# Pacing of the edge-row gathers on the Pool queue, set separately for the two relational layers

A Trainium2 kernel in raw Bass, reviewed for correctness before it was run.

## The reference

~~~python
import numpy as np
import jax
import jax.numpy as jnp
def _softmax(x, axis=-1):
    return jax.nn.softmax(x, axis=axis)
def _gelu(x):
    return jax.nn.gelu(x, approximate=True)
def _silu(x):
    return jax.nn.silu(x)
def _sigmoid(x):
    return jax.nn.sigmoid(x)
def _layernorm(x, axis=-1, eps=1e-05):
    m = jnp.mean(x, axis=axis, keepdims=True)
    v = jnp.var(x, axis=axis, keepdims=True)
    return (x - m) / jnp.sqrt(v + eps)
def _scatter_add(tgt, idx, src, axis=0):
    return tgt.at[idx].add(src)
def _segment_sum(src, seg, n):
    return jax.ops.segment_sum(src, seg, n)
kernel_name = 'mk_gnn_preln_d2_gnn_r32_084715'
def setup_inputs(seed: int=0):
    np.random.seed(seed)
    _w = jnp.asarray
    def _rec_inputs():
        import jax
        import jax.numpy as jnp
        _gk = jax.random.key(seed)
        x = -0.000202 + 1 * jax.random.normal(jax.random.fold_in(_gk, 1), (3125, 128), jnp.float32)
        src = jax.random.randint(jax.random.fold_in(_gk, 2), (100000,), 0, 3125, jnp.int32)
        dst = jax.random.randint(jax.random.fold_in(_gk, 3), (100000,), 0, 3125, jnp.int32)
        _o = jnp.argsort(dst, stable=True)
        src = src[_o]
        dst = dst[_o]
        edge_type_200 = jax.random.randint(jax.random.fold_in(_gk, 13), (100000,), 0, 200, jnp.int32)
        edge_weight1 = jax.random.uniform(jax.random.fold_in(_gk, 14), (100000, 1), jnp.float32, 0.0, 0.999998)
        return (x, src, dst, edge_type_200, edge_weight1)
    x, src, dst, edge_type_200, edge_weight1 = _rec_inputs()
    def _L0_gnn_setup():
        import jax, jax.numpy as jnp
        import numpy as np
        N, E, H, O, R, B = (50000, 18750, 128, 128, 200, 8)
        def _rel_layer(h, src, dst, etype, norm, V, comp, loop_w, bias, activation):
            c = comp[etype]
            num_bases, out_dim = (V.shape[0], V.shape[2])
            m = jnp.zeros((src.shape[0], out_dim), h.dtype)
            for b in range(num_bases):
                xb = h @ V[b]
                m = m + c[:, b, None] * xb[src]
            m = m * norm
            agg = jax.ops.segment_sum(m, dst, num_segments=h.shape[0])
            out = agg + bias + h @ loop_w
            return jax.nn.relu(out) if activation else out
        key = jax.random.key(seed)
        ks = jax.random.split(key, 13)
        s = 1.0 / np.sqrt(H).astype(np.float32)
        sb = 1.0 / np.sqrt(B).astype(np.float32)
        return {'feats': jax.random.normal(ks[0], (N, H), jnp.float32), 'src': jax.random.randint(ks[1], (E,), 0, N, jnp.int32), 'dst': jax.random.randint(ks[2], (E,), 0, N, jnp.int32), 'etype': jax.random.randint(ks[3], (E,), 0, R, jnp.int32), 'norm': jax.random.uniform(ks[4], (E, 1), jnp.float32), 'V1': jax.random.normal(ks[5], (B, H, H), jnp.float32) * s, 'comp1': jax.random.normal(ks[6], (R, B), jnp.float32) * sb, 'loop1': jax.random.normal(ks[7], (H, H), jnp.float32) * s, 'bias1': jnp.zeros((H,), jnp.float32), 'V2': jax.random.normal(ks[8], (B, H, O), jnp.float32) * s, 'comp2': jax.random.normal(ks[9], (R, B), jnp.float32) * sb, 'loop2': jax.random.normal(ks[10], (H, O), jnp.float32) * s, 'bias2': jnp.zeros((O,), jnp.float32)}
    _L0_gnn_all = _L0_gnn_setup()
    _L0_gnn_in = {k: v for k, v in _L0_gnn_all.items() if k in ('V1', 'comp1', 'loop1', 'bias1', 'V2', 'comp2', 'loop2', 'bias2')}
    del _L0_gnn_all
    def _L1_gnn_setup():
        import jax, jax.numpy as jnp
        import numpy as np
        N_NODES = 3125
        N_EDGES = 50000
        IN_DIM = 128
        HID_DIM = 128
        def _gcn_norm(edge_index, num_nodes):
            loops = jnp.arange(num_nodes, dtype=edge_index.dtype)
            src = jnp.concatenate([edge_index[0], loops])
            dst = jnp.concatenate([edge_index[1], loops])
            deg = jax.ops.segment_sum(jnp.ones_like(dst, dtype=jnp.float32), dst, num_segments=num_nodes)
            dinv = jnp.where(deg > 0, jax.lax.rsqrt(deg), 0.0)
            norm = dinv[src] * dinv[dst]
            return (src, dst, norm)
        def _gcn_conv(x, W, b, src, dst, norm, num_nodes):
            h = x @ W
            msg = h[src] * norm[:, None]
            out = jax.ops.segment_sum(msg, dst, num_segments=num_nodes)
            return out + b
        key = jax.random.key(seed)
        k_x, k_e, k_w1, k_w2 = jax.random.split(key, 4)
        x = jax.random.normal(k_x, (N_NODES, IN_DIM), dtype=jnp.float32)
        edge_index = jax.random.randint(k_e, (2, N_EDGES), 0, N_NODES, dtype=jnp.int64)
        s1 = 1.0 / np.sqrt(IN_DIM)
        s2 = 1.0 / np.sqrt(HID_DIM)
        W1 = jax.random.uniform(k_w1, (IN_DIM, HID_DIM), jnp.float32, -s1, s1)
        b1 = jnp.zeros((HID_DIM,), jnp.float32)
        W2 = jax.random.uniform(k_w2, (HID_DIM, HID_DIM), jnp.float32, -s2, s2)
        b2 = jnp.zeros((HID_DIM,), jnp.float32)
        return {'x': x, 'edge_index': edge_index, 'W1': W1, 'b1': b1, 'W2': W2, 'b2': b2}
    _L1_gnn_all = _L1_gnn_setup()
    _L1_gnn_in = {k: v for k, v in _L1_gnn_all.items() if k in ('W1', 'b1', 'W2', 'b2')}
    del _L1_gnn_all
    return {'x': x, 'src': src, 'dst': dst, 'edge_type_200': edge_type_200, 'edge_weight1': edge_weight1, 'L0_gnn_V1': _L0_gnn_in['V1'], 'L0_gnn_comp1': _L0_gnn_in['comp1'], 'L0_gnn_loop1': _L0_gnn_in['loop1'], 'L0_gnn_bias1': _L0_gnn_in['bias1'], 'L0_gnn_V2': _L0_gnn_in['V2'], 'L0_gnn_comp2': _L0_gnn_in['comp2'], 'L0_gnn_loop2': _L0_gnn_in['loop2'], 'L0_gnn_bias2': _L0_gnn_in['bias2'], 'L1_gnn_W1': _L1_gnn_in['W1'], 'L1_gnn_b1': _L1_gnn_in['b1'], 'L1_gnn_W2': _L1_gnn_in['W2'], 'L1_gnn_b2': _L1_gnn_in['b2']}
def reference(x, src, dst, edge_type_200, edge_weight1, L0_gnn_V1, L0_gnn_comp1, L0_gnn_loop1, L0_gnn_bias1, L0_gnn_V2, L0_gnn_comp2, L0_gnn_loop2, L0_gnn_bias2, L1_gnn_W1, L1_gnn_b1, L1_gnn_W2, L1_gnn_b2):
    import jax
    import jax.numpy as jnp
    def _L0_gnn_ref(feats, src, dst, etype, norm, V1, comp1, loop1, bias1, V2, comp2, loop2, bias2):
        import jax, jax.numpy as jnp
        import numpy as np
        N, E, H, O, R, B = (50000, 18750, 128, 128, 200, 8)
        def _rel_layer(h, src, dst, etype, norm, V, comp, loop_w, bias, activation):
            c = comp[etype]
            num_bases, out_dim = (V.shape[0], V.shape[2])
            m = jnp.zeros((src.shape[0], out_dim), h.dtype)
            for b in range(num_bases):
                xb = h @ V[b]
                m = m + c[:, b, None] * xb[src]
            m = m * norm
            agg = jax.ops.segment_sum(m, dst, num_segments=h.shape[0])
            out = agg + bias + h @ loop_w
            return jax.nn.relu(out) if activation else out
        h = _rel_layer(feats, src, dst, etype, norm, V1, comp1, loop1, bias1, True)
        h = _rel_layer(h, src, dst, etype, norm, V2, comp2, loop2, bias2, False)
        return h
    def _L1_gnn_ref(x, edge_index, W1, b1, W2, b2):
        import jax, jax.numpy as jnp
        import numpy as np
        N_NODES = 3125
        N_EDGES = 50000
        IN_DIM = 128
        HID_DIM = 128
        def _gcn_norm(edge_index, num_nodes):
            loops = jnp.arange(num_nodes, dtype=edge_index.dtype)
            src = jnp.concatenate([edge_index[0], loops])
            dst = jnp.concatenate([edge_index[1], loops])
            deg = jax.ops.segment_sum(jnp.ones_like(dst, dtype=jnp.float32), dst, num_segments=num_nodes)
            dinv = jnp.where(deg > 0, jax.lax.rsqrt(deg), 0.0)
            norm = dinv[src] * dinv[dst]
            return (src, dst, norm)
        def _gcn_conv(x, W, b, src, dst, norm, num_nodes):
            h = x @ W
            msg = h[src] * norm[:, None]
            out = jax.ops.segment_sum(msg, dst, num_segments=num_nodes)
            return out + b
        n = x.shape[0]
        src, dst, norm = _gcn_norm(edge_index, n)
        h = _gcn_conv(x, W1, b1, src, dst, norm, n)
        h = jax.nn.relu(h)
        return _gcn_conv(h, W2, b2, src, dst, norm, n)
    edge_index = jnp.stack([src, dst])
    h = jnp.maximum(_layernorm(x, axis=-1), 0.0)
    x = x + _L0_gnn_ref(h, src, dst, edge_type_200, edge_weight1, L0_gnn_V1, L0_gnn_comp1, L0_gnn_loop1, L0_gnn_bias1, L0_gnn_V2, L0_gnn_comp2, L0_gnn_loop2, L0_gnn_bias2)
    h = jnp.maximum(_layernorm(x, axis=-1), 0.0)
    x = x + _L1_gnn_ref(h, edge_index, L1_gnn_W1, L1_gnn_b1, L1_gnn_W2, L1_gnn_b2)
    return x
_drawn_inputs = setup_inputs
def setup_inputs(seed=0):
    import zlib
    import numpy as np
    out = dict(_drawn_inputs(seed))
    spreads = {'L0_gnn_bias1': (0.0, 0.1),
     'L0_gnn_bias2': (0.0, 0.483),
     'L1_gnn_b1': (0.0, 0.8),
     'L1_gnn_b2': (0.0, 0.439)}
    factors = {'L1_gnn_W1': 5.214, 'L1_gnn_W2': 3.276}
    for name, (base, spread) in spreads.items():
        noise = np.random.default_rng([zlib.crc32(name.encode()), seed]).standard_normal(out[name].shape)
        drawn = base * np.exp(spread * noise) if base else spread * noise
        out[name] = jnp.asarray(drawn.astype(out[name].dtype))
    for name, factor in factors.items():
        out[name] = (out[name] * factor).astype(out[name].dtype)
    return out
~~~

## The kernel before

This version passed the check below.

Parts that the change does not touch are left out, as marked.

~~~python
from contextlib import ExitStack
import concourse.bass as bass
import numpy as np
from concourse import mybir
ALU = mybir.AluOpType
ACT = mybir.ActivationFunctionType
AX = mybir.AxisListType
F32, F16, BF16, I32, U8 = mybir.dt.float32, mybir.dt.float16, mybir.dt.bfloat16, mybir.dt.int32, mybir.dt.uint8
P = 128
N, D, E, R, NB = 3125, 128, 100000, 200, 8
GROUPS = -(-N // P)
LAST_ROWS = N - (GROUPS - 1) * P
TILES = 784
GATHERED = -(-E // P)
RAW = 7
XG = 5
QUAD = 4
QUADS = -(-GROUPS // QUAD)
PASS = 7
PASSES = 3
LAST_BLOCKS = GROUPS - PASSES * PASS
FIRST_EARLY = 10
STATIC = FIRST_EARLY + QUADS - 1
UNIT_AT = {(STATIC + i, 2): QUADS - 1 + i for i in range(6)}
UNIT_AT.update({at: QUADS + 5 + i for i, at in enumerate(((22, 1), (22, 2), (22, 3), (23, 0), (23, 1), (23, 2), (23, 3), (24, 0), (24, 1)))})
UNITS = PASSES * QUADS
EARLY_BIAS = 2
SLOTS = 5
CARRIED_SLABS, FIRST_CARRIED, CARRIED_BLOCKS = 2, 16, 24
FIRST_TILES = 16
CHUNK = 8
SLOTS_RING = 8
RING = SLOTS_RING * CHUNK
CHUNKS = TILES // CHUNK
CPG = 4
NODES = P // CPG
SRC_BLOCKS = GROUPS
TW = 7
MAX_AT = NODES - 1
CN = MAX_AT + TW
MARGIN = CN + 2
ZW = MARGIN + P + CN + 1
KEYS = SRC_BLOCKS * TW
HALF = CHUNK // 2
HALVES = CHUNKS * 2
HALF_MAX_AT = 13
HN = HALF_MAX_AT + TW
PE_ROW = CHUNK + 2
HALF_ROW = HALF + 1
WORDS, AT_BITS, EDGE_AT, HALF_BITS, HALF_EDGE_AT = 4, 5, 20, 4, 16
PICK_HALVES = ((0, 13), (13, 12))
PICK_SIXTHS = (((0, 5), (5, 9), (9, 13)), ((13, 17), (17, 21), (21, 25)))
PICKED = 22 * CPG
SOURCES = 4
SPLIT_GROUPS = 5
FIRST_PICK, END_PICK = CPG + 1, CHUNKS - 2
COEF_RING = 8
ET = 8
ET_CHUNKS = TILES // ET
RH = R // 2
TYPE_ROWS, TYPE_COLS = 125, E // 125
PAD_DST = 4000
EPS = 1e-5
# ... lines 64 to 78 left out
def semaphore(nc, t, ctx, name):
    if t.second_branch and t.numbers:
        return ctx.enter_context(nc.semaphore(name, num=t.numbers.pop()))
    made = ctx.enter_context(nc.semaphore(name))
# ... lines 83 to 91 left out
def prepare(nc, io, t):
    x, src, dst, norm = io["x"], io["src"], io["dst"], io["edge_weight1"]
    with ExitStack() as ctx:
        sb = lambda n, s, d: ctx.enter_context(nc.sbuf_tensor("pre_" + n, s, d))
        sem = lambda n: ctx.enter_context(nc.semaphore("pre_" + n))
# ... lines 97 to 115 left out
        ps = lambda n: ctx.enter_context(nc.psum_tensor("pre_" + n, [P, 512], F32))
# ... lines 117 to 377 left out
class Coefficients:
    def __init__(self, nc, io, t, ctx, name):
        self.nc, self.io, self.t = nc, io, t
        sem = lambda n: semaphore(nc, t, ctx, f"{name}_{n}")
        self.etype = ctx.enter_context(nc.sbuf_tensor(f"{name}_types", [RH, 2, ET * P], U8))
        self.onehot = ctx.enter_context(nc.sbuf_tensor(f"{name}_onehot", [RH, 2, 2, ET * P], BF16))
        self.ps = ctx.enter_context(nc.psum_tensor(f"{name}_ps", [P, 512], F32))
        self.etype_in = [sem(f"types_in{s}") for s in range(4)]
        self.summed, self.sum_ready = ctx.enter_context(nc.sbuf_tensor(f"{name}_summed", [P, ET, 2 * NB], F32)), sem("sum_ready")
# ... lines 387 to 392 left out
           .then_inc(self.etype_in[s], 16)
    def make_onehot(self, eng, m, quarter_m, s):
        after(eng, self.product_done, m - 1)
        eng.wait_ge(self.etype_in[s], (quarter_m + 1) * 16)
        for h in range(2):
            ins = self.nc.vector.tensor_scalar(self.onehot[:, s % 2, h, :], self.etype[:, s % 2, :], self.t.type_id[0:RH, h:h + 1],
                                               None, ALU.is_equal)
        ins.then_inc(self.onehot_ready, 1)
    def multiply(self, eng, m, s):
        after(eng, self.coef_ready, m)
        eng.wait_ge(self.onehot_ready, m + 1)
        for e in range(ET):
            for h in range(2):
                ins = self.nc.tensor.matmul(self.ps[:, e * 6 * NB:(e + 1) * 6 * NB], self.onehot[:, s, h, e * P:(e + 1) * P],
                                            flat(self.t.comp[:, h, :, :]), start=(h == 0), stop=(h == 1))
        ins.then_inc(self.product_done, 1)
    def scale(self, eng, m, slot=None):
        eng.wait_ge(self.product_done, m + 1)
        self.nc.vector.tensor_reduce(self.summed[:, :, :], self.ps[:, 0:ET * 6 * NB].rearrange("p (e c n) -> p e n c", c=3, n=2 * NB),
                                     AX.X, ALU.add).then_inc(self.sum_ready, 1)
        eng.wait_ge(self.sum_ready, m + 1)
        for l in range(2):
            into = self.t.coef[l][:, bass.ds(m * ET if l or slot is None else slot * ET, ET), :]
            ins = self.nc.vector.tensor_tensor(into,
                                               self.summed[:, :, :].rearrange("p e (l b) -> p l e b", l=2)[:, l, :, :],
                                               self.t.norm[:, bass.ds(m * ET, ET)].unsqueeze(2).to_broadcast([P, ET, NB]), ALU.mult)
        ins.then_inc(self.coef_ready, 1)
class Finish:
    def __init__(self, nc, t, ctx, name, layer, whole=True):
        self.nc, self.t, self.layer, self.in_chunks = nc, t, layer, not whole
        sb = lambda n, s, d: ctx.enter_context(nc.sbuf_tensor(f"{name}_{n}", s, d))
        sem = lambda n: semaphore(nc, t, ctx, f"{name}_{n}")
        self.sem_passed = sem("passed")
        self.ZT = sb("ZT", [P, NB, P], F32) if whole else None
        self.h_stage, self.hT = sb("h_stage", [P, P], F32), sb("hT", [P, P], F32)
        self.ps_h = ctx.enter_context(nc.psum_tensor(f"{name}_ps_h", [P, 512], F32))
        self.ps_o = self.ps_h[:, 3 * P:4 * P] if layer == 0 and not whole else ctx.enter_context(nc.psum_tensor(f"{name}_ps_o", [P, 512], F32))
        self.ps_last = self.ps_o
        self.staged, self.turned, self.hT_ready = sem("staged"), sem("turned"), sem("hT_ready")
        self.out_done, self.h_new, self.rows_out = sem("out_done"), sem("h_new"), sem("rows_out")
        if layer == 1:
            self.xs, self.r = (sb("xs", [P, P], F32), sb("r", [P, P], F32)) if whole else (t.norm[:, P:2 * P], t.norm[:, 2 * P:3 * P])
            self.hp = sb("hp", [P, P], F32) if whole else t.norm[:, 3 * P:4 * P]
            self.hn = sb("hn", [P, P], F32) if whole else t.norm[:, 4 * P:5 * P]
            self.parts, self.hnT = sb("parts", [P, 3, P], BF16), sb("hnT", [P, P], F32)
            self.stats, self.mv, self.roots = sb("stats", [P, 6], F32), sb("mv", [P, 2], F32), sb("roots", [P, 2], F32)
            self.xs_ready, self.xs_kept, self.var_ready, self.sd_ready = sem("xs_ready"), sem("xs_kept"), sem("var_ready"), sem("sd_ready")
            self.hn_ready, self.hn_turned, self.hnT_ready = sem("hn_ready"), sem("hn_turned"), sem("hnT_ready")
            self.w1_done, self.parts_ready, self.parts_kept = sem("w1_done"), sem("parts_ready"), sem("parts_kept")
            self.chain = sem("chain")
    def bank(self, g):
        return self.ps_last if is_group(g, GROUPS - 1) else self.ps_o
    def hold(self, act, sem, value):
        if isinstance(value, int) and value <= 0:
            return
        act.wait_ge(sem, value)
        act.sem_inc(self.sem_passed, 1)
    def act_stage(self, act, g):
        self.hold(act, self.turned, g)
        self.nc.scalar.activation(self.h_stage[:, :], one(self.t.H, g), ACT.Copy).then_inc(self.staged, 1)
    def act_hT(self, act, g):
        self.hold(act, self.out_done, g)
        self.hold(act, self.turned, g + 1)
        self.nc.scalar.activation(self.hT[:, :], self.ps_h[:, 0:P], ACT.Copy).then_inc(self.hT_ready, 1)
    def pe_turn(self, pe, g):
        after(pe, self.hT_ready, g)
        pe.wait_ge(self.staged, g + 1)
        self.nc.tensor.transpose(self.ps_h[:, 0:P], self.h_stage[:, :], self.t.ident[:, :]).then_inc(self.turned, 1)
    def pe_out(self, pe, g, ZT):
        t, m = self.t, self.nc.tensor
        if self.bank(g) is self.ps_o:
            after(pe, self.h_new if self.layer == 0 else self.parts_ready, g)
        pe.wait_ge(self.hT_ready, g + 1)
        for b in range(NB):
            m.matmul(self.bank(g)[:, 0:P], ZT[:, b, :], t.V[self.layer][:, b, :], start=(b == 0), stop=False)
        m.matmul(self.bank(g)[:, 0:P], self.hT[:, :], t.W[self.layer][:, :], start=False, stop=False)
        m.matmul(self.bank(g)[:, 0:P], t.ones[0:1, :], t.bias_row[self.layer][:, :], start=False, stop=True)\
         .then_inc(self.out_done, 1)
    def pe_out_last(self, pe, ZT, ready, count):
        t, m, bank, g = self.t, self.nc.tensor, self.bank(GROUPS - 1), GROUPS - 1
        pe.wait_ge(self.hT_ready, g + 1)
        m.matmul(bank[:, 0:P], self.hT[:, :], t.W[self.layer][:, :], start=True, stop=False)
        m.matmul(bank[:, 0:P], t.ones[0:1, :], t.bias_row[self.layer][:, :], start=False, stop=False)
        pe.wait_ge(ready, count)
        for b in range(NB):
            ins = m.matmul(bank[:, 0:P], ZT[:, b, :], t.V[self.layer][:, b, :], start=False, stop=(b == NB - 1))
        ins.then_inc(self.out_done, 1)
    def pe_turn_new(self, pe, g):
        pe.wait_ge(self.hn_ready, g + 1)
        self.nc.tensor.transpose(self.ps_h[:, P:2 * P], self.hn[:, :], self.t.ident[:, :]).then_inc(self.hn_turned, 1)
    def pe_w1(self, pe, g):
        pe.wait_ge(self.hnT_ready, g + 1)
        self.nc.tensor.matmul(self.bank(g)[:, P:2 * P], self.hnT[:, :], self.t.W[2][:, :], start=True, stop=True).then_inc(self.w1_done, 1)
    def act_relu(self, act, g, rows_dram):
        self.hold(act, self.out_done, g + 1)
        self.nc.scalar.activation(one(self.t.H, g), self.bank(g)[:, 0:P], ACT.Relu).then_inc(self.h_new, 1)
        self.hold(act, self.h_new, g + 1)
        act.dma_start(rows_dram[bass.ds(g * P, P), :], one(self.t.H, g)).then_inc(self.rows_out, 16)
    def act_x(self, act, g):
        self.hold(act, self.xs_ready, g + 1)
        self.nc.scalar.activation(one(self.t.X, g), self.xs[:, :], ACT.Copy).then_inc(self.xs_kept, 1)
        self.hold(act, self.var_ready, g + 1)
        self.nc.scalar.activation(self.roots[:, :], self.roots[:, :], ACT.Sqrt).then_inc(self.sd_ready, 1)
    def act_hnT(self, act, g):
        self.hold(act, self.w1_done, g)
        self.hold(act, self.hn_turned, g + 1)
        self.nc.scalar.activation(self.hnT[:, :], self.ps_h[:, P:2 * P], ACT.Copy).then_inc(self.hnT_ready, 1)
    def act_parts(self, act, g, rows_dram=None):
        t, s = self.t, self.nc.scalar
        self.hold(act, self.parts_ready, g + 1)
        if rows_dram is not None:
            s.activation(one(t.HP[0], g), self.hp[:, :], ACT.Copy).then_inc(self.parts_kept, 1)
        out = t.S[0][:, bass.ds(g, 1), :, :].rearrange("p a b c -> p (a b) c")
        s.activation(out, self.parts[:, :, :], ACT.Copy).then_inc(self.parts_kept, 1)
        if rows_dram is not None:
            self.hold(act, self.parts_kept, 2 * (g + 1))
            act.dma_start(rows_dram[bass.ds(g * P, P), :], one(t.HP[0], g)).then_inc(self.rows_out, 16)
    def dve_x(self, dve, g):
        t, v = self.t, self.nc.vector
        self.k = Chain(dve, self.chain, 8 * g)
        after(dve, self.xs_kept, g)
        dve.wait_ge(self.out_done, g + 1)
        v.tensor_tensor(self.xs[:, :], self.bank(g)[:, 0:P], one(t.X, g), ALU.add).then_inc(self.xs_ready, 1)
        dve.wait_ge(self.xs_ready, g + 1)
        self.k.link(v.bn_stats(self.stats[:, :], self.xs[:, :]))
        dve.sem_inc(self.sem_passed, 1)
        self.k.link(v.bn_aggr(self.mv[:, :], self.stats[:, :]))
        v.tensor_scalar(self.roots[:, 0:1], self.mv[:, 1:2], EPS, None, ALU.add)
        v.tensor_scalar(self.roots[:, 1:2], t.deg[:, bass.ds(g, 1)], 1.0, None, ALU.add).then_inc(self.var_ready, 1)
    def dve_norm(self, dve, g):
        t, v, k = self.t, self.nc.vector, self.k
        dve.wait_ge(self.sd_ready, g + 1)
        k.link(v.reciprocal(self.roots[:, :], self.roots[:, :]))
        v.tensor_scalar(t.dinv[:, bass.ds(g, 1)], self.roots[:, 1:2], 1.0, None, ALU.mult)
        k.link(v.tensor_scalar(self.r[:, :], self.xs[:, :], self.mv[:, 0:1], self.roots[:, 0:1], ALU.subtract, ALU.mult))
        v.tensor_scalar(self.hn[:, :], self.r[:, :], 0.0, None, ALU.max).then_inc(self.hn_ready, 1)
    def dve_parts(self, dve, g):
        t, v, k = self.t, self.nc.vector, Chain(dve, self.chain, 8 * g + 4)
        after(dve, self.parts_kept, g if self.in_chunks else 2 * g)
        dve.wait_ge(self.w1_done, g + 1)
        k.link(v.tensor_scalar(self.hp[:, :], self.bank(g)[:, P:2 * P], self.roots[:, 1:2], None, ALU.mult))
        split(v, k, self.hp, self.r, self.parts, self.parts_ready)
        assert self.k.count == 4 and k.count == 4
def split(v, k, whole, r, parts, done):
    k.link(v.tensor_scalar(parts[:, 0, :], whole[:, :], 1.0, None, ALU.mult))
    k.link(v.tensor_tensor(r[:, :], whole[:, :], parts[:, 0, :], ALU.subtract))
    k.link(v.tensor_scalar(parts[:, 1, :], r[:, :], 1.0, None, ALU.mult))
    v.tensor_tensor(parts[:, 2, :], r[:, :], parts[:, 1, :], ALU.subtract).then_inc(done, 1)
def relational_layer(nc, io, t, layer, rows_in, rows_out):
    name = f"rel{layer}"
    with ExitStack() as ctx:
        sb = lambda n, s, d: ctx.enter_context(nc.sbuf_tensor(f"{name}_{n}", s, d))
        sem = lambda n: semaphore(nc, t, ctx, f"{name}_{n}")
        ps = lambda n: ctx.enter_context(nc.psum_tensor(f"{name}_{n}", [P, 512], F32))
        idx = [sb(f"idx{i}", [P, n * CHUNK], I32) for i, n in enumerate((2, 2, 4))]
        C = [sb(f"C{i}", [P, CHUNK, NB, TW], F32) for i in range(2)]
        ZT = [sb(f"ZT{i}", [P, NB, ZW], F32) for i in range(2)]
        fin = Finish(nc, t, ctx, name, layer, whole=False)
        ps_z = [ps("ps_z0"), ps("ps_z1")]
        idx_ready = sem("idx_ready")
        ring_even, ring_odd = t.first_in if layer == 0 else (sem("ring_even"), sem("ring_odd"))
        consts_ready, match_ready, c_ready = sem("consts_ready"), sem("match_ready"), sem("c_ready")
        z_done, edges_done, zt_kept = sem("z_done"), sem("edges_done"), sem("zt_kept")
        passed = sem("waits_passed")
        ring = t.ring
        keys, nodes, lows = t.ps_c[:, 0:KEYS], t.ps_c[:, 0:TW], t.ps_c[:, 0:P]
        match = [t.ps_c[:, 256 + i * CHUNK * TW:256 + (i + 1) * CHUNK * TW].rearrange("p (i w) -> p i w", w=TW) for i in range(2)]
        node_ids = t.ps_c[:, 384:384 + SRC_BLOCKS]
        if layer == 0:
            M = [sb(f"M{i}", [P, CHUNK, KEYS], BF16) for i in range(2)]
            lo = [sb(f"lo{i}", [P, CHUNK, P], BF16) for i in range(2)]
            A = [sb(f"A{i}", [P, SRC_BLOCKS, ZW], F16) for i in range(2)]
            ps_a = [ps("ps_a0"), ps("ps_a1")]
            m_ready, m_free, a_done, a_kept = sem("m_ready"), sem("m_free"), sem("a_done"), sem("a_kept")
            deg_done, deg_kept, a_out = sem("deg_done"), sem("deg_kept"), sem("a_out")
            deg_sum, deg_summed = sb("deg_sum", [P, P], F32), sem("deg_summed")
            co = Coefficients(nc, io, t, ctx, name)
            sources, ps_p = 2, [ps("ps_p")]
        else:
            ps_early = t.carried[1]
            early_in, row_in = [sem(f"early_in{s}") for s in range(2)], sem("root_row_in")
            early_done, early_kept = sem("early_done"), sem("early_kept")
            root_row = sb("root_row", [P, QUAD * P], F32)
            roots, roots_t = t.norm[:, 5 * P:5 * P + GROUPS], t.norm[0:GROUPS, 0:P]
            plus_ready, root_ready, roots_turned, roots_kept, roots_out = (sem(n) for n in ("plus_ready", "root_ready", "roots_turned", "roots_kept", "roots_out"))
            sources, ps_p = SOURCES, [ps("ps_p0"), t.carried[0]]
            fin.ps_last = ps_p[PICKED % 2]
        src_row, pick = [sb(f"src_row{i}", [P, P], I32) for i in range(sources)], sb("pick", [P, SRC_BLOCKS, P], BF16)
        h_parts = sb("h_parts", [P, SRC_BLOCKS, 3, P], BF16)
        h_rest = t.dst[:, 0:SPLIT_GROUPS * P].rearrange("p (g n) -> p g n", n=P)
        src_in = [sem(f"src_row_in{i}") for i in range(sources)]
        split_chain, split_done = sem("split_chain"), sem("split_done")
        pick_ready, picked, row_ready = sem("pick_ready"), sem("picked"), sem("row_ready")
        block = ctx.enter_context(nc.Block())
        AHEAD = 6
        LEAD = 4
        def hold(eng, s, value):
            if isinstance(value, int) and value <= 0:
                return
            eng.wait_ge(s, value)
            eng.sem_inc(passed, 1)
        def groups(eng, body):
            for g in range(4):
                body(g, g % 2)
            ends = (FIRST_EARLY, STATIC) if layer else (GROUPS - 3,)
            for begin, end in zip((4,) + ends, ends):
                loop[0] = begin
                with eng.Fori(begin // 2, end // 2) as pair:
                    for parity in range(2):
                        body(pair * 2 + parity, parity)
            for g in range(ends[-1], GROUPS):
                body(g, g % 2)
        def chunks_of(g):
            return CHUNKS - (GROUPS - 1) * CPG if is_group(g, GROUPS - 1) else CPG
        def makes(g, j):
            return layer == 0 and not (isinstance(g, int) and g * CPG + j + AHEAD >= ET_CHUNKS)
        loop = [0]
        def unit_of(g, j):
            if layer == 0:
                return None
            if isinstance(g, int):
                return UNIT_AT.get((g, j))
            return g - FIRST_EARLY if loop[0] == FIRST_EARLY and j == 2 else None
        def blocks_of(u):
            first = u // QUADS * PASS if isinstance(u, int) else 0
            return first, first + PASS
        def bank(b, n):
            return b[:, 0:n * CN].rearrange("p (a n) -> p a n", n=CN)
        def half_bank(b):
            return b[:, 0:SRC_BLOCKS * HN].rearrange("p (a n) -> p a n", n=HN)
        def first_picks(c):
            return isinstance(c, int) and FIRST_PICK <= c < END_PICK and c % 2 == 1
        def number(g, j):
            return 2 * g - 2 + j // 2
        def gathers(s, late=False):
            return CHUNK if late else CHUNK - (1 if layer == 1 else s % 2)
        def landings(half, s, late=False):
            if layer == 1 and late:
                return PICKED // 2 * (gathers(s) * 16) + (half - PICKED // 2) * (CHUNK * 16)
            if layer == 0 and s % 2 == 1:
                return half * (CHUNK * 16) if isinstance(half, int) and half < 3 else half * (gathers(s) * 16) + 2 * 16
            return half * (gathers(s) * 16)
        @block.gpsimd
        def _(pool):
            g_ = nc.gpsimd
            def stage(which, c):
                n = (2, 2, 4)[which] * CHUNK
                g_.tensor_copy(idx[which][:, :], t.idx[:, bass.ds(c * CHUNK, n)]).then_inc(idx_ready, 1)
            def half_way(c):
                at = c - LEAD
                if layer == 0:
                    hold(pool, co.product_done, at + (AHEAD + 1) if not (isinstance(c, int) and at + (AHEAD + 1) > ET_CHUNKS) else ET_CHUNKS)
                else:
                    hold(pool, picked, 2 * at + 4 if not (isinstance(c, int) and at + 2 > PICKED) else 2 * PICKED)
            def chunk(m, s, is_end=False, late=False):
                c = m * SLOTS_RING + s
                hold(pool, edges_done, c - LEAD)
                landed = (ring_even, ring_odd)[s % 2]
                hold(pool, landed, landings(m * (SLOTS_RING // 2) + s // 2, s, late))
                if s in (0, 2, 4):
                    hold(pool, idx_ready, m * 3 + (s // 2 - 2))
                if not is_end and s in (0, 2, 6):
                    stage({0: 1, 2: 2, 6: 0}[s], c + 2)
                which, start = (s // 2, s % 2) if s < 4 else (2, s - 4)
                for i in range(gathers(s, late)):
                    if isinstance(c, int) and c * CHUNK + i >= GATHERED:
                        break
                    if i == HALF:
                        half_way(c)
                    n = start * CHUNK + i
                    g_.indirect_dma_start(ring[:, s * CHUNK + i, :], None, rows_in,
                                          bass.IndirectOffsetOnAxis(ap=idx[which][:, n:n + 1], axis=0)).then_inc(landed, 16)
            def ahead_of(c, h):
                if layer == 0:
                    begun = {(5, 0): 1, (5, 1): 3, (6, 0): 5, (6, 1): 6, (7, 0): 7, (7, 1): 8}
                    hold(pool, co.product_done, begun.get((c, h), 0))
                elif c == 3:
                    hold(pool, split_done, 4 + h)
                elif c >= 4 and h == 1:
                    hold(pool, picked, 2 * c - 4)
                elif c >= 4:
                    hold(pool, picked if c == 4 else edges_done, 2 if c == 4 else c - 4)
            for c in range(FIRST_TILES // CHUNK if layer == 0 else 0, SLOTS_RING):
                landed = (ring_even, ring_odd)[c % 2]
                hold(pool, landed, landings(c // 2, c))
                if c == SLOTS_RING - 2:
                    stage(0, SLOTS_RING)
                for i in range(c * CHUNK, c * CHUNK + (CHUNK if layer == 0 and c < 4 else gathers(c))):
                    if i % HALF == 0:
                        ahead_of(c, i // HALF % 2)
                    g_.indirect_dma_start(ring[:, i, :], None, rows_in, bass.IndirectOffsetOnAxis(ap=t.idx[:, i:i + 1], axis=0))\
                      .then_inc(landed, 16)
            rounds = CHUNKS // SLOTS_RING
            with pool.Fori(1, PICKED // SLOTS_RING if layer else rounds) as m:
                for s in range(SLOTS_RING):
                    chunk(m, s)
            if layer == 1:
                for s in range(SLOTS_RING):
                    chunk(PICKED // SLOTS_RING, s, late=True)
            for s in range(CHUNKS % SLOTS_RING):
                chunk(rounds, s, is_end=True, late=layer == 1)
        if layer == 0:
            @block.sync
            def _(sp):
                for m in range(AHEAD):
                    co.load(sp, m, m % 4)
                def load_sources(g, j):
                    k, s = number(g + 1, j), j // 2
                    after(sp, pick_ready, 2 * k - 2)
                    rows = io["src"].rearrange("(a n) -> a n", a=1)
                    sp.dma_start(src_row[s][:, :], rows[:, bass.ds((g * CPG + (CPG + j)) * (CHUNK * P) + (CHUNK - 1) * P, P)].to_broadcast([P, P]))\
                      .then_inc(src_in[s], 16)
                def store_slab(q, parity):
                    sp.dma_start(t.A_dram[bass.ds(q, 1), :, :].rearrange("a p (b n) -> (a p) b n", n=P),
                                 A[parity][:, :, MARGIN:MARGIN + P]).then_inc(a_out, 16)
                def group(g, parity):
                    for j in range(chunks_of(g)):
                        if makes(g, j):
                            co.load(sp, g * CPG + (j + AHEAD), (j + AHEAD) % 4)
                        if j % 2 == 1 and not (isinstance(g, int) and not first_picks((g + 1) * CPG + j)):
                            load_sources(g, j)
                        if j == 1 and not is_group(g, 0):
                            sp.wait_ge(a_kept, (g * CPG + 1) * 2)
                            store_slab(g - 1, 1 - parity)
                groups(sp, group)
                sp.wait_ge(a_kept, HALVES)
                store_slab(GROUPS - 1, (GROUPS - 1) % 2)
                sp.wait_ge(a_out, 16 * GROUPS)
        else:
            @block.sync
            def _(sp):
                def load_sources(k, s):
                    after(sp, pick_ready, 2 * (k - (SOURCES - 1)))
                    rows = io["src"].rearrange("(a n) -> a n", a=1)
                    sp.dma_start(src_row[s][:, :], rows[:, bass.ds(k * (CHUNK * P) + (CHUNK - 1) * P, P)].to_broadcast([P, P]))\
                      .then_inc(src_in[s], 16)
                def load_early(u, s):
                    b0, b1 = blocks_of(u)
                    q = u % QUADS if isinstance(u, int) else u
                    n = quad_slabs(q)
                    sp.wait_ge(early_done, u - 1 + EARLY_BIAS)
                    sp.dma_start(t.early_slots[s][:, 0:n, :, :].rearrange("p n b d -> p n (b d)"),
                                 t.A_dram[bass.ds(q * QUAD, n), :, b0 * P:b1 * P].rearrange("n p d -> p n d")).then_inc(early_in[s], 16)
                    if b0 == 0:
                        sp.wait_ge(early_kept, u + EARLY_BIAS)
                        sp.dma_start(root_row[:, 0:n * P], t.root_dram[bass.ds(q * QUAD, n), :].rearrange("(a n) d -> a (n d)", a=1).to_broadcast([P, n * P]))\
                          .then_inc(row_in, 16)
                def group(g, parity):
                    for j in range(chunks_of(g)):
                        c = g * CPG + j
                        if not (isinstance(c, int) and c + (SOURCES - 1) >= PICKED):
                            load_sources(c + (SOURCES - 1), (j + SOURCES - 1) % SOURCES)
                        own = unit_of(g, 2) if j == 0 else None
                        if own is not None and not (isinstance(own, int) and own > 2 * QUADS - 3):
                            load_early(own, parity)
                        here = unit_of(g, j)
                        if isinstance(here, int) and 2 * QUADS - 4 < here < UNITS - 1:
                            load_early(here + 1, (here + 1) % 2)
                for k in range(SOURCES - 1):
                    load_sources(k, k)
                sp.wait_ge(roots_kept, 1)
                sp.dma_start(t.root_dram[:, :], roots_t).then_inc(roots_out, 16)
                sp.wait_ge(roots_out, 16)
                groups(sp, group)
                for q in range(2):
                    sp.wait_ge(early_done, UNITS - 1 + q + EARLY_BIAS)
                    s = (UNITS + q) % 2
                    sp.dma_start(t.early_slots[s][:, :, 0:LAST_BLOCKS, :].rearrange("p n b d -> p n (b d)"),
                                 t.A_dram[q * QUAD:(q + 1) * QUAD, :, PASSES * PASS * P:].rearrange("n p d -> p n d")).then_inc(t.last_in[q], 16)
        @block.vector
        def _(dve):
            v = nc.vector
            if layer == 0:
                v.tensor_copy(node_ids, t.node_id[:, :]).then_inc(consts_ready, 1)
                v.tensor_copy(keys, t.iota[:, :]).then_inc(consts_ready, 1)
                dve.wait_ge(consts_ready, 2)
                for m in range(AHEAD):
                    co.make_onehot(dve, m, m // 4, m % 4)
                    if m:
                        co.scale(dve, m - 1, m - 1)
            def match_nodes(c, s):
                shape = [P, CHUNK, TW]
                v.tensor_tensor(match[s], t.rel[:, bass.ds(c * CHUNK, CHUNK)].unsqueeze(2).to_broadcast(shape),
                                nodes.unsqueeze(1).to_broadcast(shape), ALU.is_equal).then_inc(match_ready, 1)
            def build_lo(c, s):
                after(dve, m_free, c)
                shape = [P, CHUNK, P]
                v.tensor_tensor(lo[s][:, :, :], lows.unsqueeze(1).to_broadcast(shape),
                                t.src_lo[:, bass.ds(c * CHUNK, CHUNK)].unsqueeze(2).to_broadcast(shape), ALU.is_equal)
            def build_keys(c, s):
                shape = [P, CHUNK, KEYS]
# ... lines 784 to 1208 left out
def dense_hidden(nc, t):
    name = "gcn0"
    with ExitStack() as ctx:
        sem = lambda n: semaphore(nc, t, ctx, f"{name}_{n}")
        ps = lambda n: ctx.enter_context(nc.psum_tensor(f"{name}_{n}", [P, 512], F32))
        wide = lambda first: flat(t.ring[:, first:first + QUAD, :])
        summed, hidden, rest = ([wide(GROUPS + QUAD * (2 * k + i)) for i in range(2)] for k in range(3))
        scale = ctx.enter_context(nc.sbuf_tensor(f"{name}_scale", [P, GROUPS], F32))
# ... lines 1217 to 1311 left out
def dense_last(nc, t, out):
    name = "gcn1"
    with ExitStack() as ctx:
        sb = lambda n, s, d: ctx.enter_context(nc.sbuf_tensor(f"{name}_{n}", s, d))
        sem = lambda n: semaphore(nc, t, ctx, f"{name}_{n}")
# ... lines 1317 to 1364 left out
class DenseTail:
    def __init__(self, nc, t, ctx, name, last):
        self.nc, self.t, self.last = nc, t, last
        sem = lambda n: semaphore(nc, t, ctx, f"{name}_{n}")
        self.z_ready, self.passed = sem("z_ready"), sem("waits_passed")
        self.layer = 1 if last else 0
        if not last:
            sb = lambda n, s, d: ctx.enter_context(nc.sbuf_tensor(f"{name}_{n}", s, d))
            ps = lambda n: ctx.enter_context(nc.psum_tensor(f"{name}_{n}", [P, 512], F32))
# ... lines 1374 to 1466 left out
class AnyOrder:
    def __init__(self, nc, t, ctx, name, rows_in):
        self.nc, self.t, self.rows_in, self.name = nc, t, rows_in, name
        sb = lambda n, s, d: ctx.enter_context(nc.sbuf_tensor(f"{name}_{n}", s, d))
        sem = lambda n: semaphore(nc, t, ctx, f"{name}_{n}")
# ... lines 1472 to 1498 left out
def any_order_relational(nc, t, layer, rows_in, rows_out):
    name = f"any_rel{layer}"
    with ExitStack() as ctx:
        ps = lambda n: ctx.enter_context(nc.psum_tensor(f"{name}_{n}", [P, 512], F32))
        C = ctx.enter_context(nc.sbuf_tensor(f"{name}_C", [P, NB, P], F32))
# ... lines 1504 to 1508 left out
        HB = NB // 2
# ... lines 1510 to 1578 left out
def any_order_gcn(nc, t, layer, rows_in, rows_out, out):
    name = f"any_gcn{layer}"
    last = layer == 1
    with ExitStack() as ctx:
        z = ctx.enter_context(nc.sbuf_tensor(f"{name}_z", [P, P], F32))
        ps_g = ctx.enter_context(nc.psum_tensor(f"{name}_ps_g", [P, 512], F32))
        tail = DenseTail(nc, t, ctx, name, last)
        way = AnyOrder(nc, t, ctx, name, rows_in)
        chain, stored = semaphore(nc, t, ctx, f"{name}_chain"), semaphore(nc, t, ctx, f"{name}_stored")
# ... lines 1588 to 1648 left out
def program(nc, io, out, force_slow=False):
    t = Tensors()
    t.numbers, t.first_branch, t.second_branch = [], False, False
    with ExitStack() as ctx:
        sb = lambda n, s, d: ctx.enter_context(nc.sbuf_tensor(n, s, d))
        dram = lambda n, s, d: nc.dram_tensor(n, s, d, kind="Internal").ap()
# ... lines 1655 to 1675 left out
        t.first_in = [ctx.enter_context(nc.semaphore(n)) for n in ("ring_even", "ring_odd")]
# ... lines 1677 to 1679 left out
        t.src_lo = first_only.enter_context(nc.sbuf_tensor("src_lo_table", [P, TILES], BF16, side="right"))
        t.key = first_only.enter_context(nc.sbuf_tensor("key_table", [P, TILES], BF16, side="right"))
        t.half_copy_at = first_only.enter_context(nc.sbuf_tensor("half_copy_at", [1, CHUNKS + 2, 4], I32, side="right"))
# ... lines 1683 to 1685 left out
        right = lambda c, n, s, d: c.enter_context(nc.sbuf_tensor(n, s, d, side="right"))
        left = lambda c, n, s, d: c.enter_context(nc.sbuf_tensor(n, s, d))
        t.HP, t.S = [None, None], [None, None]
        t.first_branch = True
        with nc.If(slow == 0):
            with ExitStack() as parts:
                t.a_in = [semaphore(nc, t, parts, f"slab_in{s}") for s in range(SLOTS)]
                t.last_in = [semaphore(nc, t, parts, f"last_blocks_in{q}") for q in range(QUADS)]
                t.ps_c = parts.enter_context(nc.psum_tensor("dve_bank", [P, 512], F32))
                with ExitStack() as edges:
# ... lines 1696 to 1701 left out
                    t.carried = [parts.enter_context(nc.psum_tensor(f"carried{i}", [P, 512], F32)) for i in range(2)]
# ... lines 1703 to 1709 left out
                t.ps_g = [parts.enter_context(nc.psum_tensor(f"ps_g{s}", [P, 512], F32)) for s in range(SLOTS - 2)] + t.carried
# ... lines 1711 to 1723 left out
_INS = ["x", "src", "dst", "edge_type_200", "edge_weight1", "L0_gnn_V1", "L0_gnn_comp1", "L0_gnn_loop1", "L0_gnn_bias1",
        "L0_gnn_V2", "L0_gnn_comp2", "L0_gnn_loop2", "L0_gnn_bias2", "L1_gnn_W1", "L1_gnn_b1", "L1_gnn_W2", "L1_gnn_b2"]
def kernel(**inputs):
# ... lines 1727 to 1732 left out
    for name in _INS:
        a = _np.ascontiguousarray(inputs[name])
        arrays[f"in_{name}_dram"] = a
        io[name] = nc.dram_tensor(f"in_{name}_dram", a.shape, _mybir.dt.from_np(a.dtype), kind="ExternalInput").ap()
    out = nc.dram_tensor("out_0_dram", (N, D), _mybir.dt.float32, kind="ExternalOutput").ap()
# ... lines 1738 to 1741 left out
~~~

## The change

The relational layers gather source rows into an eight-slot ring, and the Pool queue is held back so that it does not run too far ahead of the matmuls. The change gives the first layer a shorter lead of two chunks, while the second layer keeps four. The first half of chunk `c` is paced on `edges_done` and the second half on the coefficient products in layer 0. Descriptor generation therefore stays closer to the consuming engines.

~~~diff
--- before.py
+++ after.py
@@ -584,9 +584,9 @@
         split_chain, split_done = sem("split_chain"), sem("split_done")
         pick_ready, picked, row_ready = sem("pick_ready"), sem("picked"), sem("row_ready")
         block = ctx.enter_context(nc.Block())
         AHEAD = 6
-        LEAD = 4
+        LEAD = 4 if layer else 2
         def hold(eng, s, value):
             if isinstance(value, int) and value <= 0:
                 return
             eng.wait_ge(s, value)
~~~

## The check

The check is the build for the chip, then a run in the instruction-level simulator with its race detector on. The run must end, and the outputs must be finite and agree with the reference within bounds. The ways it can end:

A. it passes
B. a data race: two accesses to the same memory (SBUF, PSUM or DRAM) that nothing orders, a PSUM bank conflict among them
C. a semaphore race: a wait that different increments can meet, or an increment or clear that is not ordered with a wait and can change what the wait sees
D. deadlock or hang: instructions wait on each other for ever, whether the build finds the cycle, the simulator stops, or the run times out
E. NaN or inf turns up in an output or on the way
F. wrong values: finite, but they differ from the reference by more than the check allows
G. a read of memory that was never written or still holds another tile's data, or an access out of bounds
H. the build refuses the kernel: no space, an operand or instruction that the hardware rules do not allow, or a check of the builder such as low-precision accumulation
I. the chip stops the program with an error

## The review, before the run

**What changes.** In the shown code `LEAD` is read in two places, both on the Pool queue. `chunk` has `hold(pool, edges_done, c - LEAD)`, and `half_way` computes `at = c - LEAD`. Layer 1 keeps 4, so only layer 0 is affected. A smaller lead raises both thresholds, so the waits become stricter.

**Ring reuse, safe.** Chunk `c` overwrites the slot of chunk `c-8`, which needs about `edges_done >= c-7`. The wait was `c-4` and is now `c-2`, so no ordering is lost. The per-parity `landed` waits, `landings` and the `idx_ready` staging do not use `LEAD`.

**The `edges_done` wait, safe.** Chunk 8 waits for 6 and chunk 95 for 93. Earlier chunks meet these with rows that are already issued.

**The `product_done` wait, early trips.** `half_way` in layer 0 waits for `at + (AHEAD + 1)`. That was `c + 3` and is now `c + 5`. Chunk 8 waits for 13, which is the product with m = 12. That product belongs to the work of chunk 6 (`g * CPG + j + AHEAD`), whose rows were gathered before. In the middle of the loop the wait needs work tied to chunk `c-2`, so no cycle forms there.

**The `product_done` wait, last trips.** The total of `product_done` has to be counted.
- `ET_CHUNKS = 784 // 8 = 98`, and `multiply` increments once per m.
- The prologue covers m = 0..5 (`for m in range(AHEAD)` on the sync and Vector queues).
- The group loop covers m = `g*CPG + j + 6`, cut off by `makes` at `>= ET_CHUNKS`.
- The dynamic groups end at g = 21, so their largest m is 93. Groups 22 to 24 are static and stop at m = 97.
- The semaphore therefore ends at 98.

The Pool loop is `pool.Fori(1, PICKED // SLOTS_RING if layer else rounds)` with `rounds = 98 // 8 = 12`. So m runs from 1 to 11 and `c = m * SLOTS_RING + s` runs from 8 to 95.

The cap is `if not (isinstance(c, int) and at + (AHEAD + 1) > ET_CHUNKS) else ET_CHUNKS`. Inside `Fori`, `c` is a register expression and not an `int`, so the cap never applies there.

| chunk (m = 11) | lead 4 | lead 2 |
|---|---|---|
| 93 (s = 5) | 96 | 98 |
| 94 (s = 6) | 97 | 99 |
| 95 (s = 7) | 98 | 100 |

With a lead of 4 the last dynamic trip asked for exactly 98, the final value. With a lead of 2, chunk 94 asks for 99, which no increment can supply. The wait is reached because `gathers(6)` is 8 and the loop passes `i == HALF`.

Pool then stops after four gathers of chunk 94. The rest of chunk 94 and chunks 95 to 97 are never issued. The consumers of chunk 94 wait on `ring_even` for rows that do not come. The sync queue stays at `sp.wait_ge(a_kept, HALVES)`, so the block cannot end.

The static tail (c = 96, 97) has integer `c` and is capped at 98, but Pool never reaches it.

**Could something fail earlier?** Stricter waits remove no ordering, so neither a new race nor a stale read is in sight. Shapes, allocation, dtypes and numerics are untouched. `product_done` belongs to `Coefficients`, made once for layer 0, and the shown code has no other increment of it. The branch could matter: the any-order path would avoid this code. The inputs are sorted by `dst` and spread evenly, so the fast branch `nc.If(slow == 0)` should run.

**Least trusted place:** the uncapped `co.product_done` wait in `half_way` on trip m = 11, s = 6.

Chances: A 4%, B 1%, C 2%, D 91%, E 0%, F 1%, G 0%, H 1%, I 0%.

Forecast: D

## The result

The version deadlocked.

~~~text
DeadlockException: Deadlock detected!
simulate(): machine quiescent with 6 timeline(s) still parked — deadlock:
  core 0 I-10972: parked on SemWait { wait: SyncWait { sync_type: semaphore, id: 157, ant_name: Some("rel0_z_done"), wait_mode: sem_ge_imm, wait_value: Some(95), wait_reg: None }, receive_overhead_ns: 4 }
  core 0 I-1312: parked on SemWait { wait: SyncWait { sync_type: semaphore, id: 164, ant_name: Some("rel0_a_kept"), wait_mode: sem_ge_imm, wait_value: Some(194), wait_reg: None }, receive_overhead_ns: 0 }
  core 0 I-2368: parked on SemWait { wait: SyncWait { sync_type: semaphore, id: 162, ant_name: Some("rel0_m_free"), wait_mode: sem_ge_imm, wait_value: Some(96), wait_reg: None }, receive_overhead_ns: 7 }
  core 0 I-2371: parked on DeviceAcquire { device: Engine { engine: DVE, component: WAIT_STAGE }, role: OTHER, parts: DeviceParts { mask: 65535, mode: 0 } }
  core 0 I-8608: parked on SemWait { wait: SyncWait { sync_type: semaphore, id: 100, ant_name: Some("ring_even"), wait_mode: sem_ge_imm, wait_value: Some(6144), wait_reg: None }, receive_overhead_ns: 12 }
  core 0 I-960: parked on SemWait { wait: SyncWait { sync_type: semaphore, id: 175, ant_name: Some("rel0_product_done"), wait_mode: sem_ge_reg, wait_value: None, wait_reg: Some("Pool_tmp_957") }, receive_overhead_ns: 8 }
  The program has branches, so an instruction said to be still to come may never run.
  Core 0: PL is stuck at I-960 (EventSemaphore, just before kernel.py:663): rel0_product_done (Sem175) is 98 and must be >= 99. Everything found on this core that adds to it has run; PE I-8058 (Matmult, kernel.py:406) is the last in program order.
  Core 0: DVE is stuck at I-2368 (TensorTensor, kernel.py:780): rel0_m_free (Sem162) is 95 and must be >= 96. PE I-8686 (Matmult, kernel.py:960) would add 1, but comes 27 instructions after I-8608, where PE is stuck; 2 more instructions would add to it.
  Core 0: SP is stuck at I-1312 (DMACopy, kernel.py:706): rel0_a_kept (Sem164) is 190 and must be >= 194. ACT I-11012 (Activation, kernel.py:1147) would add 1, but comes 15 instructions after I-10972, where ACT is stuck; 5 more instructions would add to it.
  Core 0: PE is stuck at I-8608 (EventSemaphore, just before kernel.py:1067): ring_even (Sem100) is 6080 and must be >= 6144. PL I-712 (DMACopy, kernel.py:663) adds 16 on each pass of its loop, and PL is stuck in that loop at I-960; 39 more instructions would add to it.
[cut]
~~~

## The repair

A later version passed the same check. Against the failing version:

~~~diff
--- before.py
+++ after.py
@@ -635,19 +635,19 @@
         @block.gpsimd
         def _(pool):
             g_ = nc.gpsimd
             def stage(which, c):
                 n = (2, 2, 4)[which] * CHUNK
                 g_.tensor_copy(idx[which][:, :], t.idx[:, bass.ds(c * CHUNK, n)]).then_inc(idx_ready, 1)
             def half_way(c):
                 at = c - LEAD
                 if layer == 0:
-                    hold(pool, co.product_done, at + (AHEAD + 1) if not (isinstance(c, int) and at + (AHEAD + 1) > ET_CHUNKS) else ET_CHUNKS)
+                    hold(pool, a_done, 2 * at + 2)
                 else:
                     hold(pool, picked, 2 * at + 4 if not (isinstance(c, int) and at + 2 > PICKED) else 2 * PICKED)
             def chunk(m, s, is_end=False, late=False):
                 c = m * SLOTS_RING + s
                 hold(pool, edges_done, c - LEAD)
                 landed = (ring_even, ring_odd)[s % 2]
                 hold(pool, landed, landings(m * (SLOTS_RING // 2) + s // 2, s, late))
                 if s in (0, 2, 4):
                     hold(pool, idx_ready, m * 3 + (s // 2 - 2))
~~~

## Why

**The fault.** The line `LEAD = 4 if layer else 2` raises a threshold in `half_way` above the total that its semaphore can reach. In layer 0, `at = c - LEAD`, and Pool waits for `co.product_done` to reach `at + (AHEAD + 1)`. With `AHEAD = 6` that was `c + 3`, and after the change it is `c + 5`.

**The supply.** `multiply` adds one to `product_done` for each m. `makes` stops at `ET_CHUNKS = 784 // 8 = 98`, so the semaphore ends at 98. The tool confirms this: it stands at 98 and "Everything found on this core that adds to it has run".

**The cap that does not hold.** The expression falls back to `ET_CHUNKS` only under `isinstance(c, int)`. In `pool.Fori(1, PICKED // SLOTS_RING if layer else rounds)` the chunk number comes from a register. The parked wait has mode `sem_ge_reg`. `rounds` is 12, so the loop runs m = 1 to 11 and c = 8 to 95. With the old lead, c = 95 asked for exactly 98. With the new lead, c = 93 asks for 98 and c = 94 asks for 99, the value in the message.

**The order of events.**
- Pool passes the entry waits of chunk 94 (m = 11, s = 6) and issues four gathers. It reaches `if i == HALF:` and stops in `half_way`. The rest of chunk 94 and chunks 95 to 97 come later on its queue.
- `ring_even` shows this. Before chunk 94 it holds 47 × 128 = 6016, and four gathers add 64, which gives 6080. PE is parked for 6144 = 48 × 128, all of chunk 94.
- The PE matmul that would raise `rel0_m_free` to 96 comes 27 instructions after PE's stop. DVE waits for it at chunk 96, in `build_lo`.
- ACT waits for `rel0_z_done` at 95. Its next addition to `rel0_a_kept` comes 15 instructions after that wait.
- SP waits for `a_kept` at 194 = (24 × 4 + 1) × 2, the `j == 1` wait of the last group.

Nothing comes round to Pool as a cycle. Pool waits for an increment that does not exist, and the others wait behind it.

**The repair.** One line does the work: `hold(pool, a_done, 2 * at + 2)` replaces the `product_done` wait. The `LEAD` line is not in the repair, so the shorter lead stays. The new threshold is `2c - 2`. It is 186 at c = 94 and 192 at c = 97, the last chunk that reaches `half_way` (776 + 4 < 782).

The total of `a_done` is set in lines left out. The final `sp.wait_ge(a_kept, HALVES)` with `HALVES = CHUNKS * 2`, that is 196, suggests two per chunk, 196 in all. On that reading every threshold lies below the total, and the work waited for belongs to chunk `c - 2`. No cap is then needed in the loop or in the tail. This is a cure: the impossible demand is gone, and the version passed with the race detector on.

**Not settled.** Keeping a lead of 4 for `half_way` alone should also work, because its largest dynamic demand is 98 (not run). The evidence does not say which of the two paces better.

## On a chip

Yes. A wait for 99 on a semaphore that ends at 98 is never met, so Pool and the engines behind it would hang until the runtime's timeout. This rests on the code's counts and on the Trainium skill's page "Debugging Trainium Hangs", which lists unsatisfiable semaphore waits as a cause of kernel hangs; the version was not run on a chip.

## The review in hindsight

The forecast was right, and so was the place. The deciding step was to test the cap for the kind of value it meets: "Inside `Fori`, `c` is a register expression and not an `int`, so the cap never applies there." With that, the last loop trips could be set against the total of 98, and chunk 94 asked for 99. The tool reports the same two numbers. The predicted stop after four gathers also agrees with `ring_even` at 6080.

One detail was wrong. The review said that the sync queue "stays at `sp.wait_ge(a_kept, HALVES)`", which is a wait for 196. The tool shows it parked for 194, the earlier `sp.wait_ge(a_kept, (g * CPG + 1) * 2)` at g = 24. Chunks 0 to 94 had been counted in `a_kept` at 190, so the wait for 194 comes first on that queue. This does not touch the cause.

## What to carry to other kernels

When a lead or look-ahead constant changes, recompute each wait that uses it at the last trip of each loop, and compare it with the final value of the semaphore. A cap guarded by `isinstance(c, int)` protects unrolled trips only; inside a run-time loop the bare expression is what the engine waits for. A higher threshold on the same counting semaphore gives up no ordering that the lower one had, but it can ask for more increments than there are, above all where the old value met the total exactly.
